# A change to a kernel

A Trainium2 kernel in Tile for eight cores. Each change is traced through the code before it is run; then its result is given, and at the end why.

## The inputs

From the reference program:

~~~python
kernel_name = 'mk_perceiver_d1_seqx_r2_49ff15'
~~~

The reference program's inputs, by name, type and shape, before any split over the cores:

~~~text
x: bfloat16 [1, 512, 512]
ctx_768: bfloat16 [1, 8192, 384]
L0_xattn_Wq: bfloat16 [512, 1024]
L0_xattn_Wk: bfloat16 [384, 1024]
L0_xattn_Wv: bfloat16 [384, 1024]
L0_xattn_Wo: bfloat16 [1024, 512]
L0_xattn_bo: bfloat16 [512]
L0_attn_Wq: bfloat16 [512, 512]
L0_attn_Wk: bfloat16 [512, 512]
L0_attn_Wv: bfloat16 [512, 512]
L0_attn_Wo: bfloat16 [512, 512]
L0_ffn_router_w: bfloat16 [512, 8]
L0_ffn_w_in: bfloat16 [8, 512, 512]
L0_ffn_b_in: bfloat16 [8, 512]
L0_ffn_w_out: bfloat16 [8, 512, 512]
L0_ffn_b_out: bfloat16 [8, 512]
~~~

## The kernel

This version passes the check below.

~~~python
import math
import ml_dtypes
import numpy as np
import concourse.bass as bass
import concourse.tile as tile
from concourse import mybir
BF = mybir.dt.bfloat16
F32 = mybir.dt.float32
ACT = mybir.ActivationFunctionType
ALU = mybir.AluOpType
GROUPS = [list(range(8))]
NC = 8
EPS = 1e-5
BIG = 3.0e38
RLO, RHI = 2.0**-100, 2.0**60
def input_shard_spec():
    ax = ("core_a", "core_b", "hbm")
    return {
        "x": (None, ax, None),
        "ctx_768": (None, ax, None),
        "L0_attn_Wq": (ax, None),
        "L0_attn_Wk": (ax, None),
        "L0_attn_Wv": (ax, None),
        "L0_attn_Wo": (ax, None),
    }
def _tables():
    bf = ml_dtypes.bfloat16
    cst = np.zeros((128, 272), np.float32)
    cst[:, 0:128] = np.eye(128)
    for r in range(8):
        for xx in range(16):
            cst[16 * r + xx, 128 + xx] = 1.0
    cst[:, 144:272] = 1.0
    inv = (1.0 / 10000.0 ** (np.arange(0, 32, 2, dtype=np.float32) / np.float32(32))).astype(np.float32)
    pos = np.arange(512, dtype=np.float32)
    fr = np.outer(pos, inv).astype(np.float32)
    cos, sin = np.cos(fr), np.sin(fr)
    rope = np.zeros((8, 128, 4, 64), np.float32)
    sc = -1.0 / math.sqrt(32.0)
    for d in range(128):
        j = d % 32
        f = j % 16
        sg = -1.0 if j < 16 else 1.0
        for r in range(8):
            p = slice(64 * r, 64 * r + 64)
            rope[r, d, 0] = cos[p, f]
            rope[r, d, 1] = sg * sin[p, f]
            rope[r, d, 2] = cos[p, f] * sc
            rope[r, d, 3] = sg * sin[p, f] * sc
    mask = np.zeros((8, 128, 4, 8, 16), np.float32)
    t, r, xx = np.meshgrid(np.arange(4), np.arange(8), np.arange(16), indexing="ij")
    tok = 64 * r + 16 * t + xx
    for c in range(8):
        for i in range(128):
            mask[c, i] = np.where(tok > 64 * c + i % 64, BIG, 0.0)
    return cst.astype(bf), rope.reshape(8, 128, 256), mask.reshape(8, 128, 512).astype(bf)
class Kernel:
    slow = False
    def __init__(self, tc, ins, outs, tabs):
        self.tc, self.nc, self.ins, self.outs, self.tabs = tc, tc.nc, ins, outs, tabs
    def load(self):
        nc, sp, ins = self.nc, self.sp, self.ins
        cst_d, rope_d, mask_d = self.tabs
        S, A = nc.sync, nc.scalar
        pid = nc.sync.partition_id()
        self.junk = sp.tile([128, 512], BF, name="junk")
        nc.vector.memset(self.junk[:], 0.0)
        self.x0 = sp.tile([64, 512], BF, name="x0")
        S.dma_start(out=self.x0[:], in_=ins["x"][0])
        self.cst = sp.tile([128, 272], BF, name="cst")
        A.dma_start(out=self.cst[:], in_=cst_d[:, :])
        self.ctx = [sp.tile([128, 4, 384], BF, tag=("kall", "cx1")[i], name=f"ctx{i}") for i in range(2)]
        cv = ins["ctx_768"][0].rearrange("(k p) c -> p k c", p=128)
        wqv = ins["L0_xattn_Wq"][:, :].rearrange("(c p) n -> p c n", p=128)
        wkv = ins["L0_xattn_Wk"][:, :].rearrange("(c p) n -> p c n", p=128)
        wvv = ins["L0_xattn_Wv"][:, :].rearrange("(c p) n -> p c n", p=128)
        self.wq = sp.tile([128, 4, 1024], BF, tag="wq", name="wq")
        self.wk = [sp.tile([128, 3, n], BF, name=f"wk{n}") for n in (256, 768)]
        self.wv = [sp.tile([128, 3, n], BF, name=f"wv{n}") for n in (256, 768)]
        A.dma_start(out=self.wq[:, :, 0:512], in_=wqv[:, :, 0:512])
        S.dma_start(out=self.ctx[0][:], in_=cv[:, 0:4, :])
        A.dma_start(out=self.wk[0][:], in_=wkv[:, :, 0:256])
        S.dma_start(out=self.ctx[1][:], in_=cv[:, 4:8, :])
        A.dma_start(out=self.wv[0][:], in_=wvv[:, :, 0:256])
        self.aw = sp.tile([128, 2, 512], BF, name="aw")
        self.bo = sp.tile([64, 512], BF, name="bo")
        self.rope = sp.tile([128, 4, 64], F32, name="rope")
        self.mask = sp.tile([128, 512], BF, name="mask")
        self.wrb = sp.tile([128, 4, 8], BF, name="wrb")
        self.bout = sp.tile([128, 512], BF, name="bout")
        nc.gpsimd.memset(self.bout[:], 0.0)
        self.late = []
        self.late.append((self.wk[1][:], wkv[:, :, 256:1024]))
        self.late.append((self.wv[1][:], wvv[:, :, 256:1024]))
        for k, n in enumerate(("Wq", "Wk", "Wv", "Wo")):
            self.late.append((self.aw[64 * (k % 2) : 64 * (k % 2) + 64, k // 2, :], ins[f"L0_attn_{n}"][:, :]))
        self.late.append((self.wq[:, :, 512:1024], wqv[:, :, 512:1024]))
        self.late.append((self.bo[:], ins["L0_xattn_bo"][:].unsqueeze(0).to_broadcast([64, 512])))
        self.late.append((self.rope[:].rearrange("p a b -> p (a b)"), rope_d[bass.ds(pid, 1), :, :].rearrange("o p f -> (o p) f")))
        self.late.append((self.mask[:], mask_d[bass.ds(pid, 1), :, :].rearrange("o p f -> (o p) f")))
        self.late.append((self.wrb[:], ins["L0_ffn_router_w"][:, :].rearrange("(c p) n -> p c n", p=128)))
        self.late.append((self.bout[0:8, :], ins["L0_ffn_b_out"][:, :]))
        self.wo = sp.tile([128, 8, 512], BF, name="wo")
        self.win = [sp.tile([128, 4, 512], BF, name=f"win{e}") for e in range(8)]
        self.wout = [sp.tile([128, 4, 512], BF, name=f"wout{e}") for e in range(6)]
        wov = ins["L0_xattn_Wo"][:, :].rearrange("(c p) n -> p c n", p=128)
        self.bulk = [(self.wo[:, 0:4, :], wov[:, 0:4, :]), (self.wo[:, 4:8, :], wov[:, 4:8, :])]
        self.bulk += [(self.win[e][:], ins["L0_ffn_w_in"][e].rearrange("(c p) n -> p c n", p=128)) for e in range(8)]
        self.bulk += [(self.wout[e][:], ins["L0_ffn_w_out"][e].rearrange("(c p) n -> p c n", p=128)) for e in range(6)]
        self.ident = self.cst[:, 0:128]
        self.sel = self.cst[:, 128:144]
        self.mhalf = sp.tile([128, 1], F32, name="mhalf")
        nc.gpsimd.memset(self.mhalf[:], -0.5)
        self.id32 = sp.tile([64, 64], F32, name="id32")
        nc.gpsimd.tensor_copy(self.id32[:], self.cst[0:64, 0:64])
        self.wr = sp.tile([128, 4, 8], F32, name="wr")
    def late_weights(self):
        w = self.sp.tile([128, 2, 4, 512], BF, tag="wq", name="wout67")
        for e in (6, 7):
            self.wout.append(w[:, e - 6])
            self.bulk.append((w[:, e - 6], self.ins["L0_ffn_w_out"][e].rearrange("(c p) n -> p c n", p=128)))
    def load_late(self, behind):
        self.bin = self.sp.tile([8, 512], BF, tag="xn", name="bin")
        self.late.append((self.bin[:], self.ins["L0_ffn_b_in"][:, :]))
        for k, (dst, src) in enumerate(self.late):
            d = self.nc.sync.dma_start(out=dst, in_=src)
            self.after(d, behind)
    def load_bulk(self, behind):
        if not self.bulk:
            return
        dst, src = self.bulk.pop(0)
        d = self.nc.sync.dma_start(out=dst, in_=src)
        self.after(d, behind)
    def after(self, late, early):
        if self.slow:
            return
        self.tc.add_manual_dep(late.ins, early.ins.name, mybir.DependencyInfo(mybir.DependencyClass.Sync, mybir.DependencyReason.DATA), reason="paced load")
    def wcol(self, w, c, j):
        return w[0][:, c, 128 * j : 128 * j + 128] if j < 2 else w[1][:, c, 128 * j - 256 : 128 * j - 128]
    def kvbank(self, dt=F32):
        return self.pp.tile([128, 512 if dt is F32 else 1024], dt, tag="kv", name="kvb", bufs=1)
    def sbank(self):
        return self.ps.tile([128, 2, 512], F32, tag="s", name="sb", bufs=3)
    def obank(self):
        return self.pp.tile([128, 512], F32, tag="o", name="ob", bufs=1)
    def bank(self):
        return self.ps.tile([128, 512], F32, tag="b", name="bk", bufs=6)
    def warm(self, n, d):
        for _ in range(n):
            self.nc.tensor.matmul(d, lhsT=self.junk[:, 0:128], rhs=self.junk[:], start=True, stop=True)
    def layernorm(self, src, tag, fp32=False, sb=None, fill=0):
        nc, sp = self.nc, self.sp
        st = sp.tile([64, 6], F32, name=f"st{tag}")
        nc.vector.bn_stats(out=st[:], in_=src)
        if sb is not None:
            nc.scalar.copy(sb, src)
        mv = sp.tile([64, 2], F32, name=f"mv{tag}")
        nc.vector.bn_aggr(out=mv[:], in_=st[:])
        ve = sp.tile([64, 1], F32, name=f"ve{tag}")
        nc.vector.tensor_scalar(ve[:], mv[:, 1:2], EPS, None, ALU.add)
        rs = sp.tile([64, 1], F32, name=f"rs{tag}")
        nc.gpsimd.tensor_tensor(rs[:], ve[:], self.mhalf[0:64, :], op=ALU.pow)
        dt = F32 if fp32 else BF
        xn = sp.tile([64, 512], dt, tag="xf" if fp32 else "xn", name=f"xn{tag}")
        self.ln = nc.vector.tensor_scalar(xn[:], src if sb is None else sb, mv[:, 0:1], rs[:], ALU.subtract, ALU.mult)
        if fill:
            self.warm(fill, self.obank()[:])
        ps = self.obank()[:] if fp32 else self.obank()[:].bitcast(BF)
        ident = self.id32[:] if fp32 else self.ident[0:64, 0:64]
        for c in range(4):
            nc.tensor.transpose(ps[:, 64 * c : 64 * c + 64], xn[:, 128 * c : 128 * c + 128], ident)
        xt = sp.tile([128, 4, 64], BF, name=f"xt{tag}")
        nc.vector.tensor_copy(xt[:].rearrange("p c t -> p (c t)"), ps[:, 0:256])
        if not fp32:
            return xt
        x32 = sp.tile([128, 4, 64], F32, name=f"x32{tag}")
        nc.scalar.copy(x32[:].rearrange("p c t -> p (c t)"), ps[:, 0:256])
        return xt, x32
    def front(self):
        nc, sp = self.nc, self.sp
        self.qm = [sp.tile([128, 256], BF, name=f"qm{h}") for h in range(2)]
        self.qall = [sp.tile([128, 8, 256], BF, tag=f"qall{h}", name=f"qall{h}") for h in range(2)]
        self.xta = self.layernorm(self.x0[:], "a", fill=10)
    def proj_q(self, h, cc):
        nc = self.nc
        ps = self.kvbank()
        for d in range(4):
            for c in range(4):
                nc.tensor.matmul(ps[:, 64 * d : 64 * d + 64], lhsT=self.wq[:, c, 512 * h + 128 * d : 512 * h + 128 * d + 128], rhs=self.xta[:, c, :], start=c == 0, stop=c == 3)
        nc.vector.tensor_copy(self.qm[h][:], ps[:, 0:256])
        inc = cc.remote_dma_broadcast_einops(self.qall[h][:], self.qm[h][:], remote_sem=cc.sems[10 + h], repeat="R p f -> S p R f")
        cc.wait_inc(cc.sems[10 + h], inc, acquire=[self.qall[h][:]])
    def ctx_transpose(self, i):
        nc, sp = self.nc, self.sp
        self.ctxT[i] = sp.tile([128, 3, 512], BF, name=f"ctxT{i}")
        for c in range(3):
            ps = self.sbank()[:].rearrange("p a n -> p (a n)").bitcast(BF)
            for k in range(4):
                nc.tensor.transpose(ps[:, 128 * k : 128 * k + 128], self.ctx[i][:, k, 128 * c : 128 * c + 128], self.ident)
            if c % 2 == 0:
                nc.vector.tensor_copy(self.ctxT[i][:, c, :], ps[:, 0:512])
            else:
                nc.scalar.copy(self.ctxT[i][:, c, :], ps[:, 0:512])
    def weights_exchange(self, cc):
        nc, sp = self.nc, self.sp
        wt = sp.tile([128, 2, 4, 128], BF, name="wtl")
        ps = self.kvbank(BF)
        for g in range(2):
            for c in range(4):
                o = (4 * g + c) * 128
                nc.tensor.transpose(ps[:, o : o + 128], self.aw[:, g, 128 * c : 128 * c + 128], self.ident)
        nc.vector.tensor_copy(wt[:, 0].rearrange("p c o -> p (c o)"), ps[:, 0:512])
        nc.vector.tensor_copy(wt[:, 1].rearrange("p c o -> p (c o)"), ps[:, 512:1024])
        dv = self.wt[:].rearrange("p g c w (r o) -> p g (c w) r o", r=8)
        sv = wt[:].rearrange("p g c (w o) -> p g (c w) o", w=2)
        for h in range(2):
            inc = cc.remote_dma_broadcast_einops(dv[:, h], sv[:, h], remote_sem=cc.sems[8 + h], repeat="R p m o -> S p m R o")
            cc.wait_inc(cc.sems[8 + h], inc, acquire=[self.wt[:, h]])
    def rotated_weights(self, c, u, behind):
        sv = self.wt[:, 0, c].rearrange("p w (h u j) -> p (w h) u j", u=2, j=16)
        dv = self.wrot[:, c].rearrange("p w (h u j) -> p (w h) u j", u=2, j=16)
        self.after(self.nc.vector.tensor_copy(dv[:, :, u, :], sv[:, :, 1 - u, :]), behind)
    def proj_k(self, j, i, ps=None):
        nc = self.nc
        ps = self.kvbank() if ps is None else ps
        for c in range(3):
            nc.tensor.matmul(ps[:], lhsT=self.wcol(self.wk, c, j), rhs=self.ctxT[i][:, c, :], start=c == 0, stop=c == 2)
        self.KT[j, i] = self.sp.tile([128, 512], BF, tag=f"KT{i}", name=f"KT{i}", bufs=2)
        nc.vector.tensor_copy(self.KT[j, i][:], ps[:])
    def proj_v(self, j, i, ps=None):
        nc = self.nc
        ps = self.kvbank() if ps is None else ps
        for k in range(4):
            for c in range(3):
                nc.tensor.matmul(ps[:, 128 * k : 128 * k + 128], lhsT=self.ctxT[i][:, c, 128 * k : 128 * k + 128], rhs=self.wcol(self.wv, c, j), start=c == 0, stop=c == 2)
        self.V[j, i] = self.Vb[i][j % 2]
        nc.vector.tensor_copy(self.V[j, i][:, :, :, 0:64], ps[:].rearrange("p (k a d) -> p k a d", k=4, a=2))
    def alloc_kv(self):
        sp = self.sp
        self.KT, self.V = {}, {}
        self.Vb = [[sp.tile([128, 4, 2, 65], BF, name=f"V{i}{k}") for k in range(2)] for i in range(2)]
        for v in self.Vb[0] + self.Vb[1]:
            self.nc.gpsimd.memset(v[:, :, :, 64:65], 1.0)
        self.recv = [sp.tile([128, 4, 256], BF, name=f"recv{j}") for j in range(8)]
        self.wt = sp.tile([128, 2, 4, 2, 512], BF, tag="wt", name="wtall")
        self.wrot = sp.tile([128, 4, 2, 512], BF, name="wrot")
        self.OT = [sp.tile([128, 64], BF, name=f"OT{j}") for j in range(8)]
    def qk(self, u):
        nc = self.nc
        j, hq, kp = u // 8, (u // 4) % 2, u % 4
        s = self.sbank()
        for i in range(2):
            k = 2 * kp + i
            for a in range(2):
                p = slice(64 * a, 64 * a + 64)
                q = self.qall[j // 4][p, :, 64 * (j % 4) + 32 * hq : 64 * (j % 4) + 32 * hq + 32].rearrange("p r (t x) -> p t r x", t=2)
                nc.tensor.matmul(s[:, a, 256 * i : 256 * i + 256], lhsT=self.KT[j, k // 4][p, 128 * (k % 4) : 128 * (k % 4) + 128], rhs=q, start=True, stop=not self.slow)
            if self.slow:
                self.subtract_max(s, j, hq, i)
        P = self.sp.tile([128, 2, 512], BF, tag="P", name="P", bufs=4)
        self.exps[u] = nc.scalar.activation(out=P[:], in_=s[:], func=ACT.Exp, scale=0.125)
        self.P[u] = P
    def pv(self, u, cc):
        nc = self.nc
        j, hq, kp = u // 8, (u // 4) % 2, u % 4
        if kp == 0:
            self.O = self.obank()
        P, O = self.P.pop(u), self.O
        for i in range(2):
            k = 2 * kp + i
            for a in range(2):
                for t in range(2):
                    o = 65 * (2 * t + a)
                    nc.tensor.matmul(O[:, o : o + 65], lhsT=P[:, a, 256 * i + 128 * t : 256 * i + 128 * t + 128], rhs=self.V[j, k // 4][:, k % 4, a, :], start=(k == 0 and a == 0 and t == 0), stop=(k == 7), skip_group_check=True)
        if kp == 3:
            if hq == 0:
                self.osb = self.sp.tile([128, 4, 4, 64], BF, tag="osb", name="osb", bufs=2)
            osb = self.osb
            ov = O[:, 0:260].rearrange("p (t a f) -> p t a f", t=2, a=2)
            nc.vector.tensor_copy(osb[:, 2 * hq : 2 * hq + 2, 0:2, :], ov[:, :, :, 0:64])
            if u == 63:
                nc.scalar.copy(osb[:, 2 * hq : 2 * hq + 2, 2:4, :], ov[:, :, :, 64:65].to_broadcast([128, 2, 2, 64]))
        if kp == 3 and u < 63:
            lb = self.sp.tile([128, 2, 2, 1], F32, tag="lb", name="lb", bufs=2)
            nc.vector.tensor_copy(lb[:], ov[:, :, :, 64:65])
            nc.vector.tensor_copy(osb[:, 2 * hq : 2 * hq + 2, 2:4, :], lb[:].to_broadcast([128, 2, 2, 64]))
        if kp == 3:
            if hq == 1:
                inc = cc.remote_dma_broadcast_einops(self.recv[j][:], osb[:].rearrange("p t a f -> p t (a f)"), remote_sem=cc.sems[j], rearrange="R (S p) t f -> S (R p) t f")
                cc.wait_inc(cc.sems[j], inc, acquire=[self.recv[j][:]])
    def combine(self, j, bank=None):
        nc = self.nc
        ps = (bank or self.kvbank)()
        r = self.recv[j]
        for g in (1, 0):
            for t in range(4):
                nc.tensor.matmul(ps[:, 64 * g + 16 * t : 64 * g + 16 * t + 16], lhsT=r[:, t, 128 * g : 128 * g + 128], rhs=self.sel, start=True, stop=True)
        rinv = self.sp.tile([128, 64], F32, tag="rinv", name="rinv", bufs=2)
        cb = self.sp.tile([128, 128], F32, tag="comb", name="comb")
        nc.vector.tensor_copy(cb[:], ps[:, 0:128])
        nc.vector.reciprocal(rinv[:], cb[:, 64:128])
        nc.vector.tensor_tensor(self.OT[j][:], cb[:, 0:64], rinv[:], op=ALU.mult)
        self.in_range(j, rinv)
    def in_range(self, j, rinv):
        if self.slow:
            return
        g = self.nc.gpsimd
        if j == 0:
            self.ok = self.sp.tile([128, 64], F32, name="ok")
            g.memset(self.ok[:], 1.0)
        for k, (lim, op) in enumerate(((RLO, ALU.is_ge), (RHI, ALU.is_le))):
            c = self.sp.tile([128, 64], F32, tag=f"rc{k}", name=f"rc{k}")
            g.tensor_scalar(c[:], rinv[:], lim, None, op)
            g.tensor_tensor(self.ok[:], self.ok[:], c[:], op=ALU.mult)
    def cross(self):
        nc, tc = self.nc, self.tc
        self.exps, self.P = {}, {}
        self.ctxT = [None, None]
        shared = [r[:] for r in self.recv] + [self.wt[:]] + [q[:] for q in self.qall] + ([self.mall[:]] if self.slow else [])
        with tc.collective(replica_groups=GROUPS, shared_outs=shared, sems=13) as cc:
            self.proj_q(0, cc)
            self.ctx_transpose(0)
            if self.slow:
                self.load_late(None)
                self.ctx_transpose(1)
                self.proj_q(1, cc)
                self.late_weights()
                self.max_pass(cc)
            self.proj_k(0, 0)
            if not self.slow:
                self.ctx_transpose(1)
            self.qk(0)
            self.proj_k(0, 1, self.obank()[:])
            if not self.slow:
                self.load_late(self.exps[0])
            self.proj_v(0, 0)
            for s in range(32):
                j, r = s // 4, s % 4
                for u in (2 * s + 1, 2 * s + 2):
                    if u < 64:
                        self.qk(u)
                if r % 2:
                    self.between(s, cc)
                if s > 0:
                    self.pv(2 * s - 1, cc)
                if r % 2:
                    self.pv(2 * s, cc)
                    self.project(j, r)
                else:
                    self.project(j, r)
                    self.pv(2 * s, cc)
                if s == 10:
                    self.after(nc.vector.tensor_copy(self.wr[:], self.wrb[:]), self.exps[20])
                if 17 <= s < 25:
                    self.rotated_weights((s - 17) // 2, (s - 17) % 2, self.exps[2 * s])
                if s >= 6:
                    self.load_bulk(self.exps[2 * s])
            self.pv(63, cc)
            self.wo_mm(5)
            self.wo_mm(6)
            self.warm(6, self.sbank()[:, 0, :])
    def between(self, s, cc):
        nc = self.nc
        j, r = s // 4, s % 4
        if s == 3:
            self.weights_exchange(cc)
        if s == 5 and not self.slow:
            self.proj_q(1, cc)
            self.late_weights()
        if s == 9:
            ps = self.kvbank(BF)
            for d in range(4):
                nc.tensor.transpose(ps[:, 8 * d : 8 * d + 8], self.bin[:, 128 * d : 128 * d + 128], self.ident[0:8, 0:8])
            self.binT = self.sp.tile([128, 32], F32, name="binT")
            nc.vector.tensor_copy(self.binT[:].rearrange("p (e d) -> p e d", d=4), ps[:, 0:32].rearrange("p (d e) -> p e d", e=8))
        if 1 < j < 7 and r == 3:
            self.combine(j - 2)
        if s == 29:
            self.combine(5)
        if s == 31:
            self.combine(6, lambda: self.sbank()[:, 0, :])
    def project(self, j, r):
        if r == 0:
            self.proj_v(j, 1)
        elif j < 7:
            (self.proj_v if r == 3 else self.proj_k)(j + 1, r == 2)
        else:
            if r == 1:
                self.wops = self.kvbank()
                self.residual()
            for m in ((), (0, 1), (2, 3), (4,))[r]:
                self.wo_mm(m)
    def residual(self):
        for b in (self.x0, self.bo):
            self.nc.tensor.matmul(self.wops[0:64, :], lhsT=self.ident[0:64, 0:64], rhs=b[:], start=b is self.x0, stop=False)
    def wo_mm(self, m):
        self.nc.tensor.matmul(self.wops[0:64, :], lhsT=self.OT[m][:], rhs=self.wo[:, m, :], start=False, stop=m == 7)
    def combine7(self):
        nc = self.nc
        ps = self.obank()
        r = self.recv[7]
        for g in (1, 0):
            for t in range(4):
                nc.tensor.matmul(ps[:, 64 * g + 16 * t : 64 * g + 16 * t + 16], lhsT=r[:, t, 128 * g : 128 * g + 128], rhs=self.sel, start=True, stop=True)
        self.warm(3, self.bank()[:])
        rinv = self.sp.tile([128, 64], F32, tag="rinv", name="rinv", bufs=2)
        nc.vector.reciprocal(rinv[:], ps[:, 64:128])
        nc.vector.tensor_tensor(self.OT[7][:], ps[:, 0:64], rinv[:], op=ALU.mult)
        self.in_range(7, rinv)
        self.wo_mm(7)
        self.x1 = self.sp.tile([64, 512], F32, tag="x1", name="x1")
    def all_in_range(self):
        nc = self.nc
        if self.slow:
            return
        self.f = self.bank()
        nc.tensor.matmul(self.f[0:1, 0:8], lhsT=self.cst[:, 144:145], rhs=self.kall[:, :, 256], start=True, stop=True)
    def need_redo(self):
        nc = self.nc
        if self.slow:
            return
        fm = self.sp.tile([1, 1], F32, name="fm")
        nc.vector.tensor_reduce(out=fm[:], in_=self.f[0:1, 0:8], axis=mybir.AxisListType.X, op=ALU.min)
        nc.vector.tensor_scalar(self.redo[:], fm[:], 127.5, None, ALU.is_lt)
    def self_attn(self, cc):
        nc, sp, tc = self.nc, self.sp, self.tc
        kall, vall = self.kall, self.vall
        xt = self.layernorm(self.wops[0:64, :], "b", sb=self.x1[:], fill=8)
        wt, wr = self.wt, self.wrot
        kx = sp.tile([128, 258], BF, name="kx")
        qk = [sp.tile([128, 4, 64], BF, name="qk0")[:], kx[:, 0:256].rearrange("p (c i) -> p c i", c=4)]
        if not self.slow:
            okm = sp.tile([128, 2], F32, name="okm")
            self.after(nc.vector.tensor_reduce(out=okm[:, 0:1], in_=self.ok[:], axis=mybir.AxisListType.X, op=ALU.min), self.ln)
            nc.gpsimd.tensor_copy(kx[:, 256:258], okm[:, 0:1].to_broadcast([128, 2]))
        else:
            nc.gpsimd.memset(kx[:, 256:258], 1.0)
        def proj(u):
            ts = []
            for g, w in ((0, wt[:, 0]), (1, wr)):
                s = self.bank()
                t = sp.tile([128, 4, 64], F32, tag=f"rt{g}", name=f"rt{g}")
                for d in range(4):
                    for c in range(4):
                        nc.tensor.matmul(s[:, 64 * d : 64 * d + 64], lhsT=w[:, c, u, 128 * d : 128 * d + 128], rhs=xt[:, c, :], start=c == 0, stop=c == 3)
                tab = self.rope[:, (2 if u == 0 else 0) + g, :].unsqueeze(1).to_broadcast([128, 4, 64])
                nc.vector.tensor_tensor(t[:], s[:, 0:256].rearrange("p (c i) -> p c i", c=4), tab, op=ALU.mult)
                ts.append(t)
            nc.vector.tensor_tensor(qk[u], ts[0][:], ts[1][:], op=ALU.add)
        proj(1)
        self.xhl = sp.tile([64, 2, 512], BF, tag="xf", name="xhl")
        self.after(nc.gpsimd.tensor_copy(self.xhl[:, 0, :], self.x1[:]), self.ln)
        nc.gpsimd.tensor_tensor(self.xhl[:, 1, :], self.x1[:], self.xhl[:, 0, :], op=ALU.subtract)
        inc = cc.remote_dma_broadcast_einops(kall[:], kx[:], remote_sem=cc.sems[0], repeat="R p f -> S p R f")
        proj(0)
        ps = self.bank()
        for c in range(4):
            nc.tensor.matmul(ps[0:64, :], lhsT=xt[:, c, :], rhs=wt[:, 1, c, 0, :], start=c == 0, stop=c == 3)
        vs = sp.tile([64, 512], BF, tag="vs", name="vs")
        nc.scalar.copy(vs[:], ps[0:64, :])
        inc2 = cc.remote_dma_broadcast_einops(vall[:], vs[:], remote_sem=cc.sems[1], repeat="R (t x) f -> S (R x) t f", sizes={"t": 4})
        cc.wait_inc(cc.sems[0], inc, acquire=[kall[:]])
        cc.wait_inc(cc.sems[1], inc2, acquire=[vall[:]])
        O = self.obank()
        L = sp.tile([128, 8], F32, name="L")
        R = sp.tile([128, 8], F32, name="R")
        on = sp.tile([128, 2, 4, 32], BF, name="on")
        S, PT, PP = {}, {}, {}
        def score(a, bs=(0, 1)):
            p = slice(32 * a, 32 * a + 32)
            for b in bs:
                s = S[2 * a + b] = self.kvbank() if 2 * a + b == 6 else self.bank()
                for u in range(2):
                    c = 2 * b + u
                    kk = kall[p, :, 64 * c : 64 * c + 64].rearrange("p r (t x) -> p t r x", t=4)
                    nc.tensor.matmul(s[64 * u : 64 * u + 64, :], lhsT=qk[0][p, c, :], rhs=kk, start=True, stop=True)
        def soft(n):
            s = S[n][:]
            m = sp.tile([128, 1], F32, tag="am", name="am", bufs=4)
            nc.vector.tensor_tensor_reduce(out=s, in0=s, in1=self.mask[:], scale=1.0, scalar=BIG, op0=ALU.add, op1=ALU.min, accum_out=m[:])
            PP[n] = sp.tile([128, 512], BF, tag="P", name="AP", bufs=4)
            nc.scalar.activation(out=PP[n][:], in_=s, func=ACT.Exp, scale=-1.0, bias=m[:], accum_out=L[:, n : n + 1])
        def trans(n):
            pt = S[n][:].bitcast(BF)
            for t in range(4):
                nc.tensor.transpose(pt[:, 128 * t : 128 * t + 128], PP[n][:, 128 * t : 128 * t + 128], self.ident)
            PT[n] = sp.tile([128, 512], BF, tag="APT", name="APT", bufs=4)
            if n in (2, 3):
                nc.scalar.copy(PT[n][:], pt[:, 0:512])
            else:
                nc.vector.tensor_copy(PT[n][:], pt[:, 0:512])
        def pv(n):
            a, b = n // 2, n % 2
            v = vall[:].rearrange("p t (b u a d) -> p t b u a d", b=2, u=2, a=4)
            for t in range(4):
                o = O[:, 64 * n : 64 * n + 64] if n < 6 else O2[:, 64 * n - 384 : 64 * n - 320]
                nc.tensor.matmul(o, lhsT=PT[n][:, 128 * t : 128 * t + 128], rhs=v[:, t, b, :, a, :], start=t == 0, stop=t == 3)
        def norm(lo, hi):
            nc.vector.reciprocal(R[:, 2 * lo : 2 * hi], L[:, 2 * lo : 2 * hi])
            ov = (O if lo == 0 else O2)[:].rearrange("p (a b f) -> p b a f", a=4, b=2)
            rv = R[:].rearrange("p (a b) -> p b a", b=2)
            for u in range(2):
                p = slice(64 * u, 64 * u + 64)
                nc.vector.tensor_tensor(on[p, :, lo:hi, :], ov[p, :, 0 : hi - lo, 32 * u : 32 * u + 32], rv[p, :, lo:hi].unsqueeze(3).to_broadcast([64, 2, hi - lo, 32]), op=ALU.mult)
        self.warm(2, O[:])
        for a in range(3):
            score(a)
        score(3, (0,))
        self.warm(5, O[:])
        for n in range(4):
            soft(n)
        trans(0)
        self.warm(1, O[:])
        soft(4)
        trans(1)
        self.warm(1, O[:])
        soft(5)
        trans(2)
        score(3, (1,))
        pv(0)
        soft(6)
        x2p = self.x2p = self.bank()
        self.warm(1, x2p[:])
        trans(3)
        pv(1)
        soft(7)
        nc.tensor.matmul(x2p[0:64, :], lhsT=self.ident[0:64, 0:64], rhs=self.xhl[:, 0, :], start=True, stop=False)
        trans(4)
        pv(2)
        nc.tensor.matmul(x2p[0:64, :], lhsT=self.ident[0:64, 0:64], rhs=self.xhl[:, 1, :], start=False, stop=False)
        trans(5)
        W = self.bank()
        self.warm(1, W[:])
        pv(3)
        trans(6)
        pv(4)
        self.warm(1, W[:])
        trans(7)
        pv(5)
        O2 = self.bank()
        pv(6)
        self.warm(1, W[:])
        pv(7)
        self.warm(2, W[:])
        norm(0, 3)
        norm(3, 4)
        pt = self.bank()[:].bitcast(BF)
        for b in range(2):
            nc.tensor.transpose(pt[:, 128 * b : 128 * b + 128], on[:, b].rearrange("p a d -> p (a d)"), self.ident)
        onT = sp.tile([128, 4, 64], BF, name="onT")
        nc.vector.tensor_copy(onT[:].rearrange("p c i -> p (c i)"), pt[:, 0:256])
        for c in range(4):
            nc.tensor.matmul(x2p[0:64, :], lhsT=onT[:, c, :], rhs=wt[:, 1, c, 1, :], start=False, stop=c == 3)
        self.x2 = sp.tile([64, 512], F32, tag="xb", name="x2")
    def moe(self):
        nc, sp, tc = self.nc, self.sp, self.tc
        xt, x32 = self.layernorm(self.x2p[0:64, :], "c", fp32=True, sb=self.x2[:], fill=8)
        lg = self.kvbank()
        H = [self.bank() for b in range(4)]
        self.expert_in(0, xt, H[0][:], (0,))
        for c in range(4):
            nc.tensor.matmul(lg[0:64, 0:8], lhsT=x32[:, c, :], rhs=self.wr[:, c, :], start=c == 0, stop=c == 3)
        self.all_in_range()
        top = sp.tile([64, 8], F32, name="top")
        nc.vector.max(out=top[:], in_=lg[0:64, 0:8])
        nm = sp.tile([64, 1], F32, name="nm")
        nc.vector.tensor_scalar(nm[:], top[:, 0:1], -1.0, None, ALU.mult)
        ex = sp.tile([64, 8], F32, name="ex")
        es = sp.tile([64, 1], F32, name="es")
        nc.scalar.activation(out=ex[:], in_=lg[0:64, 0:8], func=ACT.Exp, bias=nm[:], accum_out=es[:])
        mk = sp.tile([64, 8], F32, name="mk")
        nc.vector.scalar_tensor_tensor(out=mk[:], in0=lg[0:64, 0:8], scalar=top[:, 1:2], in1=ex[:], op0=ALU.is_ge, op1=ALU.mult)
        er = sp.tile([64, 1], F32, name="er")
        nc.vector.reciprocal(er[:], es[:])
        gate = sp.tile([64, 8], BF, name="gate")
        nc.vector.tensor_scalar(gate[:], mk[:], er[:], None, ALU.mult)
        self.expert_in(0, xt, H[0][:], (1,))
        self.need_redo()
        hgs = [self.expert_act(0, H[0][:])]
        self.expert_in(1, xt, H[1][:])
        hgs.append(self.expert_act(1, H[1][:]))
        G = self.obank()
        for e in range(8):
            nc.tensor.matmul(G[:, 64 * e : 64 * e + 64], lhsT=gate[:, e : e + 1].to_broadcast([64, 128]), rhs=self.ident[0:64, 0:64], start=True, stop=True)
        gt = self.bank()
        nc.tensor.matmul(gt[0:8, 0:64], lhsT=gate[:], rhs=self.ident[0:64, 0:64], start=True, stop=True)
        Gs = sp.tile([128, 8, 64], BF, name="Gs")
        nc.vector.tensor_copy(Gs[:].rearrange("p e i -> p (e i)"), G[:])
        gts = sp.tile([128, 64], BF, name="gts")
        nc.gpsimd.memset(gts[:], 0.0)
        nc.vector.tensor_copy(gts[0:8, :], gt[0:8, 0:64])
        for b in (2, 3):
            self.expert_in(b, xt, H[b][:])
            self.expert_gate(b - 2, hgs[b - 2], Gs)
            hgs.append(self.expert_act(b, H[b][:]))
        for b in (2, 3):
            self.expert_gate(b, hgs[b], Gs)
        Y = [self.kvbank(), self.obank()]
        zs = [slice(256 * z, 256 * z + 256) for z in range(2)]
        for z in range(2):
            nc.tensor.matmul(Y[z][0:64, 0:256], lhsT=gts[:], rhs=self.bout[:, zs[z]], start=True, stop=False, skip_group_check=True)
        oall = self.oall
        ob = [sp.tile([64, 256], BF, name=f"ob{z}") for z in range(2)]
        with tc.collective(replica_groups=GROUPS, shared_outs=[o[:] for o in oall], sems=2) as cc:
            for z in range(2):
                for b in range(4):
                    for u in range(2):
                        e = 2 * b + u
                        for d in range(4):
                            h = d % 2
                            nc.tensor.matmul(Y[z][64 * h : 64 * h + 64, 0:256], lhsT=hgs[b][:, u, d, :], rhs=self.wout[e][:, d, zs[z]], start=(h == 1 and e == 0 and d == 1), stop=(e == 7 and d >= 2), skip_group_check=True)
                yh = sp.tile([64, 256], F32, tag=f"rt{z}", name="yh")
                nc.vector.tensor_tensor(yh[:], Y[z][64:128, 0:256], self.x2[:, zs[z]], op=ALU.add)
                nc.vector.tensor_tensor(ob[z][:], Y[z][0:64, 0:256], yh[:], op=ALU.add)
                inc = cc.remote_dma_broadcast_einops(oall[z][:], ob[z][:], remote_sem=cc.sems[z], repeat="R p f -> S p R f")
                cc.wait_inc(cc.sems[z], inc, acquire=[oall[z][:]])
                eng = nc.sync if z == 0 else nc.scalar
                eng.dma_start(out=self.outs[0][0].rearrange("(r p) f -> p r f", r=8)[:, :, zs[z]], in_=oall[z][:])
    def expert_in(self, b, xt, H, us=(0, 1)):
        nc = self.nc
        for u in us:
            e = 2 * b + u
            for d in range(4):
                o = H[:, 256 * u + 64 * d : 256 * u + 64 * d + 64]
                for c in range(4):
                    nc.tensor.matmul(o, lhsT=self.win[e][:, c, 128 * d : 128 * d + 128], rhs=xt[:, c, :], start=c == 0, stop=c == 3)
    def expert_act(self, b, H):
        nc = self.nc
        bias = self.binT[:, 8 * b : 8 * b + 8].unsqueeze(2).to_broadcast([128, 8, 64])
        h = H.rearrange("p (f i) -> p f i", i=64)
        nc.vector.tensor_tensor(h, h, bias, op=ALU.add)
        hg = self.sp.tile([128, 2, 4, 64], BF, tag="P", name="hg", bufs=4)
        nc.scalar.activation(out=hg[:].rearrange("p e d i -> p (e d i)"), in_=H, func=ACT.Gelu_apprx_tanh)
        return hg
    def expert_gate(self, b, hg, Gs):
        for u in range(2):
            self.nc.vector.tensor_tensor(hg[:, u], hg[:, u], Gs[:, 2 * b + u, :].unsqueeze(1).to_broadcast([128, 4, 64]), op=ALU.mult)
    def run(self):
        tc = self.tc
        with tc.sbuf_pool(name="sb", bufs=1) as self.sp, tc.psum_pool(name="ps", bufs=1) as self.pp, tc.manual_schedule(engines={mybir.EngineType.PE, mybir.EngineType.Activation, mybir.EngineType.DVE}):
            self.load()
            self.alloc_kv()
            with tc.psum_pool(name="ps2", bufs=1) as self.ps:
                self.front()
                self.cross()
            with tc.psum_pool(name="ps3", bufs=1) as self.ps:
                self.kall = self.sp.tile([128, 8, 258], BF, tag="kall", name="kall")
                self.vall = self.sp.tile([128, 4, 512], BF, tag="cx1", name="vall")
                self.oall = [self.sp.tile([64, 8, 256], BF, tag=f"qall{z}", name=f"oall{z}") for z in range(2)]
                with tc.collective(replica_groups=GROUPS, shared_outs=[self.kall[:], self.vall[:]], sems=2) as cc:
                    self.combine7()
                    self.self_attn(cc)
                self.moe()
class MaxKernel(Kernel):
    slow = True
    def alloc_kv(self):
        super().alloc_kv()
        self.mall = self.sp.tile([128, 8, 64], BF, tag="vs", name="mall")
    def max_pass(self, cc):
        nc, sp = self.nc, self.sp
        mx = sp.tile([128, 4, 16], BF, name="mx")
        for j in range(8):
            for i in range(2):
                self.proj_k(j, i)
            q2 = sp.tile([128, 4, 8, 16], BF, tag="osb", name="q2", bufs=2)
            for t in range(4):
                nc.vector.tensor_copy(q2[:, t], self.qall[j // 4][:, :, 64 * (j % 4) + 16 * t : 64 * (j % 4) + 16 * t + 16])
            for t in range(4):
                for a in range(2):
                    p = slice(64 * a, 64 * a + 64)
                    s = self.sbank()
                    for i in range(2):
                        nc.tensor.matmul(s[:, i, :], lhsT=q2[p, t].rearrange("p r x -> p (r x)"), rhs=self.KT[j, i][p, :], start=True, stop=True)
                    nc.vector.tensor_reduce(out=mx[:, t, 2 * j + a : 2 * j + a + 1], in_=s[:], axis=mybir.AxisListType.XY, op=ALU.max)
        inc = cc.remote_dma_broadcast_einops(self.mall[:], mx[:].rearrange("p t h -> p (t h)"), remote_sem=cc.sems[12], repeat="R p f -> S p R f")
        cc.wait_inc(cc.sems[12], inc, acquire=[self.mall[:]])
        gm = sp.tile([128, 64], F32, tag="rc0", name="gm")
        nc.vector.tensor_reduce(out=gm[:], in_=self.mall[:].rearrange("p r f -> p f r"), axis=mybir.AxisListType.X, op=ALU.max)
        gn = sp.tile([128, 64], BF, name="gn")
        nc.vector.tensor_scalar(gn[:], gm[:], -1.0, None, ALU.mult)
        ps = self.kvbank(BF)
        nc.tensor.transpose(ps[0:64, 0:128], gn[:], self.ident)
        self.neg = sp.tile([128, 128], BF, name="neg")
        nc.gpsimd.memset(self.neg[:], 0.0)
        nc.vector.tensor_copy(self.neg[0:64, :], ps[0:64, 0:128])
    def subtract_max(self, s, j, hq, i):
        for a in range(2):
            for t in range(2):
                o = 256 * i + 128 * t
                r = 16 * (2 * hq + t) + 2 * j + a
                self.nc.tensor.matmul(s[:, a, o : o + 128], lhsT=self.ident[:, r : r + 1].to_broadcast([128, 128]), rhs=self.neg[:], start=False, stop=t == 1)
def kernel(tc: tile.TileContext, ins: dict, outs: list) -> None:
    nc = tc.nc
    tabs = [nc.inline_tensor(v, name=f"tab{i}") for i, v in enumerate(_tables())]
    with tc.sbuf_pool(name="flag", bufs=1) as fp:
        redo = fp.tile([1, 1], mybir.dt.int32, name="redo")
        k = Kernel(tc, ins, outs, tabs)
        k.redo = redo
        k.run()
        flag = nc.values_load(redo[0:1, 0:1], min_val=0, max_val=1)
        with tc.If(flag > 0):
            MaxKernel(tc, ins, outs, tabs).run()
~~~

## The check

Each version is built for the chip and then run in the instruction-level simulator with its race detector on. The run must end, and the outputs must be finite and agree with the reference within bounds. A version can fail by a data race, a semaphore race, a deadlock, NaN or inf, wrong values, a read of memory that it has not written, or a refusal by the build. The simulator fills memory that was never written with NaN and refuses most reads of bytes that still belong to an earlier tile. Tile gives a tile its slot at its first write; tiles of one tag take their slots in the order in which the code first writes them, while other ready work may be reordered; a deadlock over slots is found when the kernel is built.

## Change 1, to the kernel above

~~~diff
--- before.py
+++ after.py
@@ -227,19 +227,22 @@
             nc.tensor.matmul(ps[:], lhsT=self.wcol(self.wk, c, j), rhs=self.ctxT[i][:, c, :], start=c == 0, stop=c == 2)
         self.KT[j, i] = self.sp.tile([128, 512], BF, tag=f"KT{i}", name=f"KT{i}", bufs=2)
         nc.vector.tensor_copy(self.KT[j, i][:], ps[:])
-    def proj_v(self, j, i, ps=None):
-        nc = self.nc
-        ps = self.kvbank() if ps is None else ps
-        for k in range(4):
+    def proj_v(self, j, kp):
+        nc = self.nc
+        ps = self.kvbank()
+        w, o = (self.wv[0], 0) if j == 0 else (self.wv[1], 128 * j - 256)
+        for i in range(2):
+            k = 2 * kp + i
             for c in range(3):
-                nc.tensor.matmul(ps[:, 128 * k : 128 * k + 128], lhsT=self.ctxT[i][:, c, 128 * k : 128 * k + 128], rhs=self.wcol(self.wv, c, j), start=c == 0, stop=c == 2)
-        self.V[j, i] = self.Vb[i][j % 2]
-        nc.vector.tensor_copy(self.V[j, i][:, :, :, 0:64], ps[:].rearrange("p (k a d) -> p k a d", k=4, a=2))
+                nc.tensor.matmul(ps[:, 256 * i : 256 * i + 256], lhsT=self.ctxT[k // 4][:, c, 128 * (k % 4) : 128 * (k % 4) + 128], rhs=w[:, c, o : o + 256], start=c == 0, stop=c == 2)
+        pv = ps[:].rearrange("p (k g a d) -> p g k a d", k=2, g=2, a=2)
+        for g in range(2):
+            nc.vector.tensor_copy(self.V[g][kp][:, :, :, 0:64], pv[:, g])
     def alloc_kv(self):
         sp = self.sp
-        self.KT, self.V = {}, {}
-        self.Vb = [[sp.tile([128, 4, 2, 65], BF, name=f"V{i}{k}") for k in range(2)] for i in range(2)]
-        for v in self.Vb[0] + self.Vb[1]:
+        self.KT = {}
+        self.V = [[sp.tile([128, 2, 2, 65], BF, name=f"V{g}{k}") for k in range(4)] for g in range(2)]
+        for v in self.V[0] + self.V[1]:
             self.nc.gpsimd.memset(v[:, :, :, 64:65], 1.0)
         self.recv = [sp.tile([128, 4, 256], BF, name=f"recv{j}") for j in range(8)]
         self.wt = sp.tile([128, 2, 4, 2, 512], BF, tag="wt", name="wtall")
@@ -271,7 +274,7 @@
             for a in range(2):
                 for t in range(2):
                     o = 65 * (2 * t + a)
-                    nc.tensor.matmul(O[:, o : o + 65], lhsT=P[:, a, 256 * i + 128 * t : 256 * i + 128 * t + 128], rhs=self.V[j, k // 4][:, k % 4, a, :], start=(k == 0 and a == 0 and t == 0), stop=(k == 7), skip_group_check=True)
+                    nc.tensor.matmul(O[:, o : o + 65], lhsT=P[:, a, 256 * i + 128 * t : 256 * i + 128 * t + 128], rhs=self.V[j % 2][kp][:, i, a, :], start=(k == 0 and a == 0 and t == 0), stop=(k == 7), skip_group_check=True)
         if kp == 3:
             if hq == 0:
                 self.osb = self.sp.tile([128, 4, 4, 64], BF, tag="osb", name="osb", bufs=2)
@@ -345,9 +348,9 @@
                     self.pv(2 * s - 1, cc)
                 if r % 2:
                     self.pv(2 * s, cc)
-                    self.project(j, r)
+                    self.project(s)
                 else:
-                    self.project(j, r)
+                    self.project(s)
                     self.pv(2 * s, cc)
                 if s == 10:
                     self.after(nc.vector.tensor_copy(self.wr[:], self.wrb[:]), self.exps[20])
@@ -379,17 +382,23 @@
             self.combine(5)
         if s == 31:
             self.combine(6, lambda: self.sbank()[:, 0, :])
-    def project(self, j, r):
-        if r == 0:
-            self.proj_v(j, 1)
-        elif j < 7:
-            (self.proj_v if r == 3 else self.proj_k)(j + 1, r == 2)
-        else:
-            if r == 1:
+    def project(self, s):
+        t = s % 8
+        j = 2 * (s // 8)
+        if s >= 28:
+            if s == 29:
                 self.wops = self.kvbank()
                 self.residual()
-            for m in ((), (0, 1), (2, 3), (4,))[r]:
+            for m in ((), (0, 1), (2, 3), (4,))[s - 28]:
                 self.wo_mm(m)
+        elif s < 3:
+            self.proj_v(0, s + 1)
+            if s == 2:
+                self.proj_k(1, 0)
+        elif t >= 6 or t < 2:
+            self.proj_v(j + 2 * (t >= 6), (t + 2) % 8)
+        elif j + 1 + (t >= 4) < 8:
+            self.proj_k(j + 1 + (t >= 4), t % 2)
     def residual(self):
         for b in (self.x0, self.bo):
             self.nc.tensor.matmul(self.wops[0:64, :], lhsT=self.ident[0:64, 0:64], rhs=b[:], start=b is self.x0, stop=False)
~~~

### Trace

1. Hunks in order.
 - `proj_v(self, j, kp)`: now covers two key tiles `k = 2*kp+i` and 256 weight columns (two head pairs). It takes one `kv` PSUM bank and makes two DVE copies, into `V[0][kp]` and `V[1][kp]`.
 - `alloc_kv`: eight V tiles `[128, 2, 2, 65]`, indexed parity g and quarter kp, replace four of `[128, 4, 2, 65]`. Only column 64 is memset.
 - `pv`: reads `self.V[j % 2][kp][:, i, a, :]`.
 - `cross`: calls `project(s)`; the order relative to `pv` is unchanged.
 - `project(s)`: a new 32-step timetable for `proj_v`, `proj_k` and the Wo matmuls.

2. Shapes in `proj_v`. For j = 0, `wv[0]` columns 0:256 are used. For j = 2, 4, 6, `wv[1]` starts at 0, 256, 512, and the last slice ends at 768, its width. `ps[:, 256*i : 256*i+256]` fills 512 fp32, one bank. Column order is 256k + 128g + 64a + d, which matches `"p (k g a d) -> p g k a d"` with k = 2, g = 2, a = 2, d = 64. `pv[:, g]` is `[128, 2, 2, 64]`, equal to the destination. Shapes are correct.

3. Accumulation bits. The group for i = 1 opens with `start` in the bank that holds the i = 0 result. The Trainium skill's PSUM page says `first_mm` clears bits over the bank, not data. The i = 0 group has already had its c = 2 matmul, so nothing accumulates there again. No loss.

4. Space. Old V: 4 tiles x 4·2·65·2 = 1040 bytes = 4160. New V: 8 x 520 = 4160. Payload is unchanged.

5. Timetable of `project(s)`.
 - s = 0, 1, 2: `proj_v(0,1)`, `proj_v(0,2)`, `proj_v(0,3)`; s = 2 also `proj_k(1,0)`.
 - s = 3, 4, 5: t = 3, 4, 5, giving `proj_k(1,1)`, `(2,0)`, `(2,1)`.
 - s = 6, 7: `proj_v(2,0)`, `proj_v(2,1)`; s = 8, 9 (j = 2, t = 0, 1): `proj_v(2,2)`, `proj_v(2,3)`.
 - s = 10 to 13: `proj_k(3,0)`, `(3,1)`, `(4,0)`, `(4,1)`. s = 14 to 17: `proj_v(4,0..3)`.
 - s = 18 to 21: K for 5 and 6. s = 22 to 25: `proj_v(6,0..3)`. s = 26, 27: `proj_k(7,0)`, `(7,1)`. s = 28 to 31: Wo work.

6. Is each KT written before `qk` reads it? `qk(8)` is in step 3 and needs `KT[1,0]`, made in step 2. `qk(10)` is in step 4 and needs `KT[1,1]`, made in step 3. `qk(24)` in step 11 needs `KT[3,0]` from step 10. `qk(56)` in step 27 needs `KT[7,0]` from step 26, and `qk(58)` in step 28 needs `KT[7,1]` from step 27. All are written earlier.

7. KT slots, `bufs=2`. `KT[2,0]` (step 4) takes the slot of `KT[0,0]`, last read by `qk(5)` in step 2. `KT[2,1]` (step 5) takes that of `KT[0,1]`, last read by `qk(7)` in step 3. `KT[4,1]` (step 13) replaces `KT[2,1]`, last read by `qk(23)` in step 11. No cycle arises.

8. Is V written before `pv` reads it at the start? Before the loop, `self.proj_v(0, 0)` writes `V[0][0]` and `V[1][0]`.
 - s = 0 (r = 0): `project(0)` = `proj_v(0,1)`, then `pv(0)`, which reads `V[0][0]`. Written.
 - s = 1 (r = 1): the code issues `self.pv(2 * s - 1, cc)` = `pv(1)`, reading `V[0][1]`, written in step 0. Then, because r is odd, `self.pv(2 * s, cc)` = `pv(2)` precedes `self.project(s)`. For u = 2, j = 0, hq = 0, kp = 2, so it reads `V[0][2][:, i, a, :]`, all 65 columns.
 - The only writer of columns 0:64 of `V[0][2]` so far would be `proj_v(0,2)`, and that is `project(1)`, which is issued after `pv(2)`.

9. Could something else have written those bytes? `alloc_kv` memsets `v[:, :, :, 64:65]` only. The V tiles have their own names as tags, so no sharing of slots gives them data. The removed code had `proj_v(j, 1)` at r = 0, which filled all of k = 4..7 in step 0; the new code puts kp = 2 in step 1 and kp = 3 in step 2. Could scheduling lift the copy ahead of the matmul? The dependency follows program order: the later DVE copy is a write after the read by `pv(2)` and waits for it. PE order is also manual. So the read precedes the write on every schedule.

10. Second instance. At s = 2 `pv(3)` is issued ahead of `project(2)` = `proj_v(0,3)`; u = 3 has kp = 3 and reads `V[0][3]`, also unfilled. By `pv(6)` and `pv(7)` (steps 3 and 4) both are filled.

11. Consequence. The tiles are partly written, so a read touches a live tile, not another tile's bytes. Unwritten bytes hold NaN in the simulator. `pv(2)` feeds NaN as `rhs` columns 0:64 into O; column 64 stays 1.0, so the sums L are finite. `osb`, `recv[0]` and `OT[0]` then carry NaN. `in_range` looks only at `rinv`, so the redo flag does not react to it.

12. Reuse later: is V overwritten too early? At s = 6, r = 2 is even, so `project(6)` = `proj_v(2,0)` precedes `pv(12)`. That writes `V[1][0]` with pair 3, while `pv(12)` has j = 1, hq = 1, kp = 0 and reads `V[1][0]`. It gets pair 3 in place of pair 1. The same holds at s = 14 (`pv(28)`) and s = 22 (`pv(44)`). Ordered accesses, but wrong data. At s = 7, 8, 9 the writes to kp = 1, 2, 3 follow `pv(13)`, `pv(14)`, `pv(15)`, so these are sound.

13. The `kv` bank. `wops` is taken at s = 29 after `combine(5)` has used the bank in `between`. Step 28 takes none and `combine(6)` uses `sbank`. No slot conflict.

14. Weighing. Two faults are certain. The earlier is the read of unfilled `V[0][2]` and `V[0][3]` in `pv(2)` and `pv(3)`; the stale pair in `pv(12)` comes later and would be finite. Since unwritten SBUF is NaN and these tiles are not another tile's bytes, the forecast is that NaN appears in the attention sum; a report naming the unwritten read itself (G) is the close alternative.

Verdict before the run: it produces NaN or inf (chance of passing: 2 in 100).

### Result

The version read memory that it had not written, or went out of bounds.

~~~text
concourse.bass_interp.WorkerFailure: Worker process crashed during simulation: 1 (exit code 1), 2 (exit code 1), 3 (exit code 1), 4 (exit code 1), 5 (exit code 1), 6 (exit code 1), 7 (exit code 1), 8 (exit code 1)
Worker 1 raised RuntimeError: Attempt to read data for sbuf tensor V02_155 (id: 43) accessed memory that's partially uninitialized
(The other workers' errors are in this exception's `raised`, and on stderr.)
~~~

## Trying a fix

Steps 8 and 9 found it: V02 in Worker 1's line is `V[0][2]`, read by `pv(2)` before `proj_v(0,2)`; 155 and 43 only label the tile. Steps 10 and 12 give the same slip at `V[0][3]` and, as premature overwrites, at `V[1][0]`. The timetable has to move.

~~~diff
--- before.py
+++ after.py
@@ -393,9 +393,11 @@
                 self.wo_mm(m)
         elif s < 3:
-            self.proj_v(0, s + 1)
+            for kp in ((1, 2), (3,), ())[s]:
+                self.proj_v(0, kp)
             if s == 2:
                 self.proj_k(1, 0)
         elif t >= 6 or t < 2:
-            self.proj_v(j + 2 * (t >= 6), (t + 2) % 8)
+            for kp in ((2,), (3,), (), (0, 1))[t % 4]:
+                self.proj_v(j + 2 * (t >= 6), kp)
         elif j + 1 + (t >= 4) < 8:
             self.proj_k(j + 1 + (t >= 4), t % 2)
~~~

Quarters 1 and 2 are now filled in step 0 and quarter 3 in step 1, ahead of `pv(1)`, `pv(2)` and `pv(3)`. Later pairs write quarters 0 and 1 in steps 7, 15 and 23, after `pv(12)`, `pv(28)` and `pv(44)`, and before `pv(16)` and its successors. Two projections in one step share the single `kv` bank, but each is copied out before the next. The K timetable, tile sizes and totals stay, so a hidden second fault seems unlikely. Chance of passing: 92 in 100.

The patched version passed the check.

The run confirms the new timetable in the simulator (not run on a chip); it tested the two edited lines only together, so neither is proven alone. The patch cures the fault. It gives up the even spread: steps 0, 7, 15 and 23 hold two V projections, steps 2, 6, 14 and 22 none. For the overwrite, `cross` could instead issue `pv(2 * s, cc)` before `self.project(s)` in steps 6, 14 and 22.

## Why change 1 failed

The deciding rule, that a matmul reading never-written bytes stops the run, comes from the message and the `rhs` of `pv(2)`. Before the change these lines were protected by `proj_v(j, 1)` at r = 0, which filled k = 4..7 at once in step 0. By the code, the result on a chip would be wrong as well: the product would use whatever bytes lay there instead of V. Not run on a chip.

The trace in hindsight. The forecast named the wrong kind of failure, though the cause was right. Step 11 is false where it says that `pv(2)` feeds NaN into O and that "`osb`, `recv[0]` and `OT[0]` then carry NaN": the run stops at the read itself. Step 14 chose NaN for the same reason and left the right outcome as "the close alternative". The recounted timetable, slot reads and 4160 bytes hold.

Step 10's `pv(3)` was never reached. Step 12's second fault is in the code at s = 6, 14 and 22, but no run shows it; the patched version lacks it, since it projects nothing in those steps and writes `V[1][0]` in steps 7, 15 and 23.

To carry over. When a producer is cut into smaller pieces and spread over loop trips, list for each piece the trip and position of its write against its first read, and against the last read of what it overwrites, including where the order of reader and writer alternates with parity; a matmul that reads the unfilled columns of a partly memset tile stops the simulator at the read, before any NaN travels.
